# Degree counting and source-block one-hots in the early stages: unrolled turns, a ScalarE helper, and one shared scratch carver

A Trainium2 kernel in raw Bass, reviewed for correctness before it was run.

## The reference

~~~python
import numpy as np
import jax
import jax.numpy as jnp
def _softmax(x, axis=-1):
    return jax.nn.softmax(x, axis=axis)
def _gelu(x):
    return jax.nn.gelu(x, approximate=True)
def _silu(x):
    return jax.nn.silu(x)
def _sigmoid(x):
    return jax.nn.sigmoid(x)
def _layernorm(x, axis=-1, eps=1e-05):
    m = jnp.mean(x, axis=axis, keepdims=True)
    v = jnp.var(x, axis=axis, keepdims=True)
    return (x - m) / jnp.sqrt(v + eps)
def _scatter_add(tgt, idx, src, axis=0):
    return tgt.at[idx].add(src)
def _segment_sum(src, seg, n):
    return jax.ops.segment_sum(src, seg, n)
kernel_name = 'mk_gnn_resnorm_d4_gnn_r32_e7ddc2'
def setup_inputs(seed: int=0):
    np.random.seed(seed)
    _w = jnp.asarray
    def _rec_inputs():
        import jax
        import jax.numpy as jnp
        _gk = jax.random.key(seed)
        x = -0.0001006 + 1 * jax.random.normal(jax.random.fold_in(_gk, 1), (3125, 96), jnp.float32)
        src = jax.random.randint(jax.random.fold_in(_gk, 2), (50000,), 0, 3125, jnp.int32)
        dst = jnp.minimum((3125 * jax.random.uniform(jax.random.fold_in(_gk, 3), (50000,)) ** 2.0).astype(jnp.int32), 99999)
        _o = jnp.argsort(dst, stable=True)
        src = src[_o]
        dst = dst[_o]
        edge_attr_32 = 0.000196303 + 1.00016 * jax.random.normal(jax.random.fold_in(_gk, 12), (50000, 32), jnp.float32)
        edge_weight = jax.random.uniform(jax.random.fold_in(_gk, 14), (50000,), jnp.float32, 0.0, 0.999998)
        return (x, src, dst, edge_attr_32, edge_weight)
    x, src, dst, edge_attr_32, edge_weight = _rec_inputs()
    def _L0_gnn_setup():
        import jax, jax.numpy as jnp
        import numpy as np
        K = 16
        ALPHA = 0.1
        key = jax.random.key(seed)
        k1, k2 = jax.random.split(key)
        N, E, D = (50000, 25000, 96)
        x = jax.random.normal(k1, (N, D), dtype=jnp.float32)
        edge_index = jax.random.randint(k2, (2, E), 0, N, dtype=jnp.int64)
        return {'x': x, 'edge_index': edge_index}
    _L0_gnn_all = _L0_gnn_setup()
    _L0_gnn_in = {k: v for k, v in _L0_gnn_all.items() if k in ()}
    del _L0_gnn_all
    def _L1_gnn_setup():
        import jax, jax.numpy as jnp
        import numpy as np
        N_NODES = 50000
        N_EDGES = 25000
        D = 96
        DEPTH = 2
        key = jax.random.key(seed)
        ks = jax.random.split(key, 8)
        scale = 1.0 / np.sqrt(D)
        x = jax.random.normal(ks[0], (N_NODES, D), dtype=jnp.float32)
        W0 = jax.random.normal(ks[1], (DEPTH, D, D), dtype=jnp.float32) * scale
        b0 = jnp.zeros((DEPTH, D), dtype=jnp.float32)
        W1 = jax.random.normal(ks[2], (DEPTH, D, D), dtype=jnp.float32) * scale
        b1 = jnp.zeros((DEPTH, D), dtype=jnp.float32)
        W2 = jax.random.normal(ks[3], (DEPTH, 2 * D, D), dtype=jnp.float32) * (1.0 / np.sqrt(2 * D))
        b2 = jnp.zeros((DEPTH, D), dtype=jnp.float32)
        edge_src = jax.random.randint(ks[4], (N_EDGES,), 0, N_NODES, dtype=jnp.int64 if jax.config.jax_enable_x64 else jnp.int32)
        edge_dst = jnp.sort(jax.random.randint(ks[5], (N_EDGES,), 0, N_NODES, dtype=jnp.int64 if jax.config.jax_enable_x64 else jnp.int32))
        return {'x': x, 'W0': W0, 'b0': b0, 'W1': W1, 'b1': b1, 'W2': W2, 'b2': b2, 'edge_src': edge_src, 'edge_dst': edge_dst}
    _L1_gnn_all = _L1_gnn_setup()
    _L1_gnn_in = {k: v for k, v in _L1_gnn_all.items() if k in ('W0', 'b0', 'W1', 'b1', 'W2', 'b2')}
    del _L1_gnn_all
    def _L2_gnn_setup():
        import jax, jax.numpy as jnp
        import numpy as np
        N_NODES = 50000
        N_EDGES = 25000
        D_FEAT = 96
        key = jax.random.key(seed)
        k1, k2, k3 = jax.random.split(key, 3)
        X = jax.random.normal(k1, (N_NODES, D_FEAT), dtype=jnp.float32)
        edge_index = jax.random.randint(k2, (2, N_EDGES), 0, N_NODES, dtype=jnp.int64)
        edge_weight = jax.random.uniform(k3, (N_EDGES,), dtype=jnp.float32)
        return {'X': X, 'edge_index': edge_index, 'edge_weight': edge_weight}
    _L2_gnn_all = _L2_gnn_setup()
    _L2_gnn_in = {k: v for k, v in _L2_gnn_all.items() if k in ()}
    del _L2_gnn_all
    def _L3_gnn_setup():
        import jax, jax.numpy as jnp
        import numpy as np
        N, E = (50000, 25000)
        DIN = DOUT = 96
        DE = 32
        def _egnn_conv(x, src, dst, edge_attr, W_msg, W_edge, W_root, b):
            msg = x[src] @ W_msg + edge_attr @ W_edge
            agg = jax.ops.segment_max(msg, dst, num_segments=x.shape[0])
            agg = jnp.where(jnp.isneginf(agg), 0.0, agg)
            return agg + x @ W_root + b
        key = jax.random.key(seed)
        ks = jax.random.split(key, 10)
        rn = lambda k, sh, sc: jax.random.normal(k, sh, jnp.float32) * sc
        return {'X': rn(ks[0], (N, DIN), 1.0), 'edge_index': jax.random.randint(ks[1], (2, E), 0, N, jnp.int32), 'edge_attr': rn(ks[2], (E, DE), 1.0), 'W1_msg': rn(ks[3], (DIN, DOUT), DIN ** (-0.5)), 'W1_edge': rn(ks[4], (DE, DOUT), DE ** (-0.5)), 'W1_root': rn(ks[5], (DIN, DOUT), DIN ** (-0.5)), 'b1': jnp.zeros((DOUT,), jnp.float32), 'W2_msg': rn(ks[6], (DOUT, DOUT), DOUT ** (-0.5)), 'W2_edge': rn(ks[7], (DE, DOUT), DE ** (-0.5)), 'W2_root': rn(ks[8], (DOUT, DOUT), DOUT ** (-0.5)), 'b2': jnp.zeros((DOUT,), jnp.float32)}
    _L3_gnn_all = _L3_gnn_setup()
    _L3_gnn_in = {k: v for k, v in _L3_gnn_all.items() if k in ('W1_msg', 'W1_edge', 'W1_root', 'b1', 'W2_msg', 'W2_edge', 'W2_root', 'b2')}
    del _L3_gnn_all
    return {'x': x, 'src': src, 'dst': dst, 'edge_attr_32': edge_attr_32, 'edge_weight': edge_weight, 'L1_gnn_W0': _L1_gnn_in['W0'], 'L1_gnn_b0': _L1_gnn_in['b0'], 'L1_gnn_W1': _L1_gnn_in['W1'], 'L1_gnn_b1': _L1_gnn_in['b1'], 'L1_gnn_W2': _L1_gnn_in['W2'], 'L1_gnn_b2': _L1_gnn_in['b2'], 'L3_gnn_W1_msg': _L3_gnn_in['W1_msg'], 'L3_gnn_W1_edge': _L3_gnn_in['W1_edge'], 'L3_gnn_W1_root': _L3_gnn_in['W1_root'], 'L3_gnn_b1': _L3_gnn_in['b1'], 'L3_gnn_W2_msg': _L3_gnn_in['W2_msg'], 'L3_gnn_W2_edge': _L3_gnn_in['W2_edge'], 'L3_gnn_W2_root': _L3_gnn_in['W2_root'], 'L3_gnn_b2': _L3_gnn_in['b2']}
def reference(x, src, dst, edge_attr_32, edge_weight, L1_gnn_W0, L1_gnn_b0, L1_gnn_W1, L1_gnn_b1, L1_gnn_W2, L1_gnn_b2, L3_gnn_W1_msg, L3_gnn_W1_edge, L3_gnn_W1_root, L3_gnn_b1, L3_gnn_W2_msg, L3_gnn_W2_edge, L3_gnn_W2_root, L3_gnn_b2):
    import jax
    import jax.numpy as jnp
    def _L0_gnn_ref(x, edge_index):
        import jax, jax.numpy as jnp
        import numpy as np
        K = 16
        ALPHA = 0.1
        N = x.shape[0]
        loop = jnp.arange(N, dtype=edge_index.dtype)
        row = jnp.concatenate([edge_index[0], loop])
        col = jnp.concatenate([edge_index[1], loop])
        deg = jax.ops.segment_sum(jnp.ones_like(col, dtype=x.dtype), col, num_segments=N)
        deg_inv_sqrt = jnp.where(deg > 0, jax.lax.rsqrt(jnp.maximum(deg, 1e-30)), 0.0)
        norm = (deg_inv_sqrt[row] * deg_inv_sqrt[col])[:, None]
        h = x
        for _ in range(K):
            h_neighbors = jax.ops.segment_sum(norm * h[row], col, num_segments=N)
            h = (1.0 - ALPHA) * h_neighbors + ALPHA * x
        return h
    def _L1_gnn_ref(x, W0, b0, W1, b1, W2, b2, edge_src, edge_dst):
        import jax, jax.numpy as jnp
        import numpy as np
        N_NODES = 50000
        N_EDGES = 25000
        D = 96
        DEPTH = 2
        n = x.shape[0]
        depth = W0.shape[0]
        for i in range(depth):
            h_self = x @ W1[i] + b1[i]
            h_nb = x @ W0[i] + b0[i]
            agg = jax.ops.segment_sum(h_nb[edge_src], edge_dst, num_segments=n)
            x = jnp.concatenate([h_self, agg], axis=-1) @ W2[i] + b2[i]
            x = x / jnp.std(x, axis=-1, ddof=1, keepdims=True)
        return x
    def _L2_gnn_ref(X, edge_index, edge_weight):
        import jax, jax.numpy as jnp
        import numpy as np
        N_NODES = 50000
        N_EDGES = 25000
        D_FEAT = 96
        dst, src = (edge_index[0], edge_index[1])
        messages = edge_weight[:, None] * X[src]
        out = jax.ops.segment_sum(messages, dst, num_segments=X.shape[0])
        return out
    def _L3_gnn_ref(X, edge_index, edge_attr, W1_msg, W1_edge, W1_root, b1, W2_msg, W2_edge, W2_root, b2):
        import jax, jax.numpy as jnp
        import numpy as np
        N, E = (50000, 25000)
        DIN = DOUT = 96
        DE = 32
        def _egnn_conv(x, src, dst, edge_attr, W_msg, W_edge, W_root, b):
            msg = x[src] @ W_msg + edge_attr @ W_edge
            agg = jax.ops.segment_max(msg, dst, num_segments=x.shape[0])
            agg = jnp.where(jnp.isneginf(agg), 0.0, agg)
            return agg + x @ W_root + b
        src, dst = (edge_index[0], edge_index[1])
        c1 = jax.nn.leaky_relu(_egnn_conv(X, src, dst, edge_attr, W1_msg, W1_edge, W1_root, b1))
        c2 = jax.nn.leaky_relu(_egnn_conv(c1, src, dst, edge_attr, W2_msg, W2_edge, W2_root, b2))
        return c2
    edge_index = jnp.stack([src, dst])
    x = _layernorm(x + _L0_gnn_ref(x, edge_index), axis=-1)
    x = _layernorm(x + _L1_gnn_ref(x, L1_gnn_W0, L1_gnn_b0, L1_gnn_W1, L1_gnn_b1, L1_gnn_W2, L1_gnn_b2, src, dst), axis=-1)
    x = _layernorm(x + _L2_gnn_ref(x, edge_index, edge_weight), axis=-1)
    x = _layernorm(x + _L3_gnn_ref(x, edge_index, edge_attr_32, L3_gnn_W1_msg, L3_gnn_W1_edge, L3_gnn_W1_root, L3_gnn_b1, L3_gnn_W2_msg, L3_gnn_W2_edge, L3_gnn_W2_root, L3_gnn_b2), axis=-1)
    return x
_drawn_inputs = setup_inputs
def setup_inputs(seed=0):
    import zlib
    import numpy as np
    out = dict(_drawn_inputs(seed))
    spreads = {'L1_gnn_b0': (0.0, 0.1),
     'L1_gnn_b1': (0.0, 0.1),
     'L1_gnn_b2': (0.0, 0.1),
     'L3_gnn_b1': (0.0, 0.1),
     'L3_gnn_b2': (0.0, 0.1)}
    factors = {}
    for name, (base, spread) in spreads.items():
        noise = np.random.default_rng([zlib.crc32(name.encode()), seed]).standard_normal(out[name].shape)
        drawn = base * np.exp(spread * noise) if base else spread * noise
        out[name] = jnp.asarray(drawn.astype(out[name].dtype))
    for name, factor in factors.items():
        out[name] = (out[name] * factor).astype(out[name].dtype)
    return out
~~~

## The kernel before

This version passed the check below.

Parts that the change does not touch are left out, as marked.

~~~python
from contextlib import ExitStack, contextmanager
import concourse.bass as bass
from concourse import mybir
F32 = mybir.dt.float32
F16 = mybir.dt.float16
I32 = mybir.dt.int32
ALU = mybir.AluOpType
ACT = mybir.ActivationFunctionType
AX = mybir.AxisListType
RMAX = bass.bass_isa.ReduceOp.max
P = 128
N, D, E, DE = 3125, 96, 50000, 32
NB = -(-N // P)
NP = NB * P
T = -(-E // P)
EP = T * P
W = 8
NW = -(-N // W)
SLOTS = -(-(T + NW) // 16) * 16
SG = -(-(SLOTS + 8) // P)
BT = -(-(T + NB) // 16) * 16
TG = -(-BT // P)
KEYS = NB * W
STEPS, ALPHA = 16, 0.1
GROUP = 4
GROUPS = [(a, min(GROUP, NB - a)) for a in range(0, NB, GROUP)]
NG = len(GROUPS)
ENDS = 5
HALF = (9, 8)
TURN = sum(HALF)
assert T % TURN == 0
EPS = 1e-5
BIG = 1.0e30
@contextmanager
def stage(nc, tag):
    used = []
    def sem(name):
        used.append(nc.alloc_semaphore(f"{name}_{tag}"))
# ... lines 39 to 45 left out
class Chain:
    def __init__(self, eng, sem):
        self.eng, self.sem, self.n = eng, sem, 0
    def __call__(self, ins):
        self.n += 1
        ins.then_inc(self.sem, 1)
        self.eng.wait_ge(self.sem, self.n)
def carver(at):
    flat, at_byte = at[:].rearrange("p i n -> p (i n)"), [0]
    def take(name, shape, dtype):
# ... lines 56 to 64 left out
    return take
def bc_mid(ap, n):
    return ap.unsqueeze(1).to_broadcast([ap.shape[0], n, ap.shape[1]])
def blocks_of(ap):
    return ap.rearrange("p (i f) -> p i f", f=D)
def bc_last(ap, n):
    return ap.unsqueeze(2).to_broadcast([ap.shape[0], ap.shape[1], n])
def square_root(nc, act, m, n, x):
# ... lines 73 to 90 left out
def scale_by_deviation(nc, v, do, m, out, t, n):
    nc.vector.tensor_scalar(m.st2[:], m.st2[:], 1.0 / D, EPS, ALU.mult, ALU.add).then_inc(m.var_ready, 1)
    inverse_root(nc, v, do, m, n, m.st2[:])
    do(nc.vector.tensor_tensor(out[:], t[:], bc_last(m.st2[:], D), ALU.mult))
def scale_of(nc, do, m, big, scale, unscale):
    k = m.ki
    do(nc.vector.tensor_scalar(k[:, 0:1], big.bitcast(I32), 23, None, ALU.logical_shift_right))
    do(nc.vector.tensor_copy(m.kf[:], k[:, 0:1]))
    do(nc.vector.tensor_scalar(m.kf[:], m.kf[:], 40.0, None, ALU.max))
    do(nc.vector.tensor_scalar(m.kg[:], m.kf[:], -1.0, 254.0 + 13.0, ALU.mult, ALU.add))
    do(nc.vector.tensor_copy(k[:, 0:1], m.kg[:]))
    do(nc.vector.tensor_scalar(scale.bitcast(I32), k[:, 0:1], 23, None, ALU.logical_shift_left))
    do(nc.vector.tensor_scalar(m.kg[:], m.kf[:], 13.0, None, ALU.subtract))
    do(nc.vector.tensor_copy(k[:, 0:1], m.kg[:]))
    do(nc.vector.tensor_scalar(unscale.bitcast(I32), k[:, 0:1], 23, None, ALU.logical_shift_left))
def prepare(nc, m, d):
    with stage(nc, "prepare") as (c, sem):
        sb = carver(m.at)
        dsti = sb("dsti", [P, T], I32)
        rowi = sb("rowi", [P, 256], I32)
        coli = sb("coli", [P, 1], I32)
        lo16, hi16 = sb("lo16", [P, T], F16), sb("hi16", [P, T], F16)
        inti = sb("inti", [P, T], I32)
        onehi = sb("onehi", [P, T * NB], F16)
        onelo = sb("onelo", [P, TURN, P], F16)
        zero16 = sb("zero16", [P, P], F16)
        totincl = sb("totincl", [P, NB], F32)
        srow = sb("srow", [P, 16 * NB], F32)
        sint = sb("sint", [P, 16 * NB], I32)
        first, ceil = sb("first", [P, NW], F32), sb("ceil", [P, NW], F32)
        firsti = sb("firsti", [P, NW + 1], I32)
        cnt, pos, dlt = sb("cnt", [P, NW], F32), sb("pos", [P, NW], F32), sb("dlt", [P, NW], F32)
        junk = sb("junk", [P, NW], F32)
        jcol, bsum, tsum = sb("jcol", [P, SG], F32), sb("bsum", [P, SG], F32), sb("tsum", [P, SG], F32)
        jcoli = sb("jcoli", [P, SG], I32)
        b8 = sb("b8", [P, SG], F32)
        b8i, ti = sb("b8i", [P, SG], I32), sb("ti", [P, SG], I32)
        dg, sg = sb("dg", [P, SG, P], I32), sb("sg", [P, SG, P], I32)
        rel, ok = sb("rel", [P, SG, P], F32), sb("ok", [P, SG, P], F32)
        hi8, lof = sb("hi8", [P, SG, P], F32), sb("lof", [P, SG, P], F32)
        edges, nodes = sem("edges_loaded"), sem("x_loaded")
        iotas, consts, chain = sem("iotas"), sem("constants"), sem("vector_chain")
        lows, free = sem("low_onehots"), sem("low_buffer_free")
        zeroed, counted = sem("psum_zeroed"), sem("degrees_counted")
        degs, prefixed, ptrs = sem("degrees"), sem("prefixes"), sem("row_pointers")
        stored, read = sem("pointers_stored"), sem("pointers_read")
        slots, rows, offs = sem("slot_rows"), sem("slot_edges"), sem("offsets_stored")
        offr, keys, turned = sem("offsets_read"), sem("slot_keys"), sem("keys_turned")
        b = c.enter_context(nc.Block())
        @b.sync
        def _(sp):
            sp.dma_start(dsti[:], d.dst_s).then_inc(edges, 16)
            sp.dma_start(m.x[:], d.x.rearrange("(i p) f -> p i f", p=P)).then_inc(nodes, 16)
            sp.wait_ge(ptrs, 1)
            sp.dma_start(d.ptr.rearrange("(i q) -> q i", q=16), m.rowptr[0:P:8, :], allow_slow_non_contiguous=True).then_inc(stored, 16)
            sp.wait_ge(stored, 16)
            sp.dma_start(srow[:], d.ptr.rearrange("(a n) -> a n", a=1).to_broadcast([P, 16 * NB])).then_inc(read, 16)
            sp.wait_ge(slots, 1)
            sp.dma_start(d.off.rearrange("(g p) -> p g", p=P), b8i[:], allow_slow_non_contiguous=True).then_inc(offs, 16)
            sp.wait_ge(offs, 16)
            sp.dma_start(m.off[:], d.off.rearrange("(a n) -> a n", a=1)).then_inc(offr, 16)
            sp.wait_ge(nodes, 16)
            sp.wait_ge(offr, 16)
        @b.gpsimd
        def _(g):
# ... lines 156 to 159 left out
            for k in range(SG):
                nc.gpsimd.indirect_dma_start(dg[:, k, :], None, d.dst_rows,
                                             bass.IndirectOffsetOnAxis(ti[:, k:k + 1], 0)).then_inc(rows, 16)
                nc.gpsimd.indirect_dma_start(sg[:, k, :], None, d.src_rows,
                                             bass.IndirectOffsetOnAxis(ti[:, k:k + 1], 0)).then_inc(rows, 16)
            g.wait_ge(rows, 32 * SG)
        @b.vector
        def _(v):
# ... lines 168 to 172 left out
            do(nc.vector.tensor_copy(jcol[:], jcoli[:]))
            do(nc.vector.tensor_scalar(m.ident[:], m.row[:, 0:P], m.col[:], None, ALU.is_equal))
            do(nc.vector.tensor_scalar(m.ident16[:], m.row[:, 0:P], m.col[:], None, ALU.is_equal))
            do(nc.vector.tensor_scalar(m.upper[:], m.row[:, 0:P], m.col[:], None, ALU.is_gt))
            do(nc.vector.tensor_scalar(m.neglow16[:], m.row[:, 0:P], m.col[:], -1.0, ALU.is_le, ALU.mult))
# ... lines 178 to 180 left out
            do(nc.vector.memset(m.padcol[:], 0.0))
            do(nc.vector.tensor_scalar(m.padcol[:, NB - 1:NB], m.col[:], float(N - (NB - 1) * P), None, ALU.is_ge))
            v.wait_ge(edges, 16)
            do(nc.vector.tensor_scalar(inti[:], dsti[:], 7, None, ALU.logical_shift_right))
            do(nc.vector.tensor_copy(hi16[:], inti[:]))
            do(nc.vector.tensor_scalar(inti[:], dsti[:], P - 1, None, ALU.bitwise_and))
            do(nc.vector.tensor_copy(lo16[:], inti[:]))
            do(nc.vector.tensor_tensor(onehi[:].rearrange("p (t i) -> p t i", i=NB), bc_last(hi16[:], NB),
                                       bc_mid(m.row16[:, 0:NB], T), ALU.is_equal))
            with v.Fori(0, T // TURN) as k:
                for h, (a, n) in enumerate(((0, HALF[0]), (HALF[0], HALF[1]))):
                    v.wait_ge(free, 2 * k + h + 1)
                    nc.vector.tensor_tensor(onelo[:, a:a + n, :], bc_last(lo16[:, bass.ds(k * TURN + a, n)], P),
                                            bc_mid(m.row16[:, 0:P], n), ALU.is_equal).then_inc(lows, 1)
            v.wait_ge(counted, 1)
            do(nc.vector.tensor_copy(m.deg[:], m.ps[:, 0, 0:NB]))
            nc.vector.tensor_scalar(m.dinv[:], m.deg[:], 1.0, None, ALU.add).then_inc(m.var_ready, 1)
            inverse_root(nc, v, do, m, 1, m.dinv[:])
            v.sem_inc(degs, 1)
            v.wait_ge(prefixed, 1)
            do(nc.vector.tensor_tensor_scan(totincl[:], m.ones[:, 0:NB], m.ps[:, 2, 0:NB], 0.0, ALU.mult, ALU.add))
            do(nc.vector.tensor_tensor(totincl[:], totincl[:], m.ps[:, 2, 0:NB], ALU.subtract))
            nc.vector.tensor_tensor(m.rowptr[:], totincl[:], m.ps[:, 1, 0:NB], ALU.add).then_inc(ptrs, 1)
            v.wait_ge(read, 16)
            do(nc.vector.tensor_copy(sint[:], srow[:]))
            do(nc.vector.tensor_scalar(firsti[:, 0:NW], sint[:, 0:NW], 7, None, ALU.logical_shift_right))
            do(nc.vector.tensor_copy(first[:], firsti[:, 0:NW]))
            do(nc.vector.tensor_scalar(srow[:], srow[:], float(P - 1), None, ALU.add))
            do(nc.vector.tensor_copy(sint[:], srow[:]))
            do(nc.vector.tensor_scalar(firsti[:, 0:NW], sint[:, 1:NW + 1], 7, None, ALU.logical_shift_right))
            do(nc.vector.tensor_copy(ceil[:], firsti[:, 0:NW]))
            do(nc.vector.tensor_tensor(cnt[:], ceil[:], first[:], ALU.subtract))
            do(nc.vector.tensor_scalar(cnt[:], cnt[:], 1.0, None, ALU.max))
            do(nc.vector.memset(junk[:], 1.0))
            do(nc.vector.tensor_tensor_scan(pos[:], junk[:], cnt[:], 0.0, ALU.mult, ALU.add))
            do(nc.vector.tensor_tensor(pos[:], pos[:], cnt[:], ALU.subtract))
            do(nc.vector.tensor_tensor(first[:], first[:], pos[:], ALU.subtract))
            do(nc.vector.tensor_copy(dlt[:], first[:]))
            do(nc.vector.tensor_tensor(dlt[:, 1:NW], first[:, 1:NW], first[:, 0:NW - 1], ALU.subtract))
            for k in range(SG):
                do(nc.vector.tensor_scalar(junk[:], pos[:], jcol[:, k:k + 1], 0.0, ALU.is_le, ALU.add,
                                           accum_out=bsum[:, k:k + 1]))
                do(nc.vector.scalar_tensor_tensor(junk[:], pos[:], jcol[:, k:k + 1], dlt[:], ALU.is_le, ALU.mult,
                                                  accum_out=tsum[:, k:k + 1]))
            do(nc.vector.tensor_tensor(tsum[:], tsum[:], jcol[:], ALU.add))
            do(nc.vector.tensor_scalar(tsum[:], tsum[:], float(T), None, ALU.min))
            do(nc.vector.tensor_scalar(b8[:], bsum[:], float(W), -float(W), ALU.mult, ALU.add))
            do(nc.vector.tensor_copy(b8i[:], b8[:]))
            nc.vector.tensor_copy(ti[:], tsum[:]).then_inc(slots, 1)
            v.wait_ge(rows, 32 * SG)
            do(nc.vector.tensor_copy(rel[:], dg[:]))
            do(nc.vector.tensor_tensor(rel[:], rel[:], bc_last(b8[:], P), ALU.subtract))
            do(nc.vector.tensor_scalar(ok[:], rel[:], 0.0, None, ALU.is_ge))
            do(nc.vector.scalar_tensor_tensor(ok[:], rel[:], float(W), ok[:], ALU.is_lt, ALU.mult))
            do(nc.vector.tensor_scalar(dg[:], sg[:], 7, 3, ALU.logical_shift_right, ALU.logical_shift_left))
            do(nc.vector.tensor_copy(hi8[:], dg[:]))
            do(nc.vector.scalar_tensor_tensor(rel[:], rel[:], 1.0, hi8[:], ALU.add, ALU.add))
            do(nc.vector.tensor_tensor(rel[:], rel[:], ok[:], ALU.mult))
            do(nc.vector.tensor_scalar(rel[:], rel[:], -1.0, None, ALU.add))
            do(nc.vector.tensor_scalar(dg[:], sg[:], P - 1, None, ALU.bitwise_and))
            nc.vector.tensor_copy(lof[:], dg[:]).then_inc(keys, 1)
            v.wait_ge(turned, 1)
            do(nc.vector.tensor_copy(m.keyT[:], m.ps[:, 4:6, :].rearrange("p a b -> p (a b)")[:, 0:SG * P]))
            do(nc.vector.tensor_copy(m.lowT[:], m.ps[:, 6:8, :].rearrange("p a b -> p (a b)")[:, 0:SG * P]))
        @b.scalar
        def _(a):
            square_root(nc, a, m, 1, m.dinv[:])
        @b.tensor
        def _(pe):
            pe.wait_ge(consts, 1)
            nc.tensor.matmul(m.ps[:, 0, 0:NB], zero16[:], zero16[:, 0:NB], start=True, stop=False,
                             skip_group_check=True).then_inc(zeroed, 1)
            pe.wait_ge(zeroed, 1)
            pe.sem_inc(free, 2)
            with pe.Fori(0, T // TURN) as k:
                for h, (a, n) in enumerate(((0, HALF[0]), (HALF[0], HALF[1]))):
                    pe.wait_ge(lows, 2 * k + h + 1)
                    for j in range(a, a + n):
                        mm = nc.tensor.matmul(m.ps[:, 0, 0:NB], onelo[:, j, :],
                                              onehi[:, bass.ds((k * TURN + j) * NB, NB)],
                                              start=False, stop=False, skip_group_check=True)
                    mm.then_inc(free, 1)
            pe.wait_ge(free, 2 + 2 * (T // TURN))
            pe.sem_inc(counted, 1)
            pe.wait_ge(degs, 1)
            nc.tensor.matmul(m.ps[:, 1, 0:NB], m.upper[:], m.deg[:], start=True, stop=True)
            nc.tensor.matmul(m.ps[:, 2, 0:NB], m.ones[:], m.deg[:], start=True, stop=True).then_inc(prefixed, 1)
            pe.wait_ge(keys, 1)
            for k in range(SG):
# ... lines 270 to 272 left out
def build_counts(nc, m, d):
    with stage(nc, "build") as (c, sem):
        sb = lambda n, s, t: c.enter_context(nc.sbuf_tensor(n, s, t))
        RING, LEAD, PER, PAIRS = 8, 4, 16, 4
# ... lines 277 to 284 left out
        def _(g):
            nc.gpsimd.memset(m.at[:, NB // 2:NB, :], 0.0).then_inc(cleared, 1)
        @b.scalar
        def _(a):
            for n in range(SLOTS // 2):
# ... lines 290 to 292 left out
                nc.scalar.activation(counts[:, n % PAIRS, :, :],
                                     m.ps[:, n % 8, :].rearrange("p (a k) -> p a k", a=2)[:, :, 0:KEYS],
                                     ACT.Copy).then_inc(copied, 1)
        @b.vector
        def _(v):
            nc.vector.memset(m.at[:, 0:NB // 2, :], 0.0).then_inc(cleared, 1)
            def onehots(s):
                if s >= RING:
# ... lines 301 to 303 left out
                nc.vector.tensor_scalar(oneplace[:, s % RING, :], m.row16[:, 0:P], m.lowT[:, s:s + 1], None,
                                        ALU.is_equal).then_inc(onehot, 1)
            for s in range(LEAD):
                onehots(s)
# ... lines 308 to 322 left out
        def _(pe):
            for s in range(SLOTS):
                pe.wait_ge(onehot, s + 1)
                if s >= 16 and s % 2 == 0:
                    pe.wait_ge(copied, s // 2 - 8 + 1)
                nc.tensor.matmul(m.ps[:, s // 2 % 8, 256 * (s % 2):256 * (s % 2) + KEYS], oneplace[:, s % RING, :],
                                 onekey[:, s % RING, :], start=True, stop=True).then_inc(product, 1)
def bucket_ranks(nc, m, d):
    with stage(nc, "ranks") as (c, sem):
        sb = carver(m.at)
        inti, hii = sb("inti", [P, T], I32), sb("hii", [P, T], I32)
        dsti, srci = sb("dsti", [P, T], I32), sb("srci", [P, T], I32)
        w, rec = sb("w", [P, T], F32), sb("rec", [P, T, 4], I32)
        hi = sb("hi", [P, T], F16)
        onehi = sb("onehi", [P, NB, T], F16)
        mask = sb("mask", [P, 2, T], I32)
        run, acc, tmp = sb("run", [P, 2, T], F32), sb("acc", [P, T], F32), sb("tmp", [P, T], F32)
        one = sb("one_row", [P, T], F32)
        cnt, tiles, base = sb("cnt", [P, NB], F32), sb("tiles", [P, NB], F32), sb("base", [P, NB], F32)
        cnti = sb("cnti", [P, NB], I32)
        rank = sb("rank", [P, T], I32)
        zeros = sb("zeros", [P, BT * 4 // 16], I32)
        chain, counted, summed = sem("rank_chain"), sem("row_counts"), sem("count_sums")
        cleared, tabz = sem("zeros_made"), sem("table_cleared")
        ld, made, stored = sem("edges_loaded"), sem("records_made"), sem("records_stored")
        b = c.enter_context(nc.Block())
        @b.sync
        def _(sp):
            sp.dma_start(srci[:], d.src_s).then_inc(ld, 16)
            sp.dma_start(dsti[:], d.dst_s).then_inc(ld, 16)
            sp.dma_start(w[:], d.w_s).then_inc(ld, 16)
            sp.wait_ge(cleared, 1)
            for q in range(16):
                n = BT * 4 // 16
                sp.dma_start(d.table.rearrange("(p t) c -> p (t c)", p=P)[:, q * n:(q + 1) * n], zeros[:]).then_inc(tabz, 16)
            sp.wait_ge(made, 1)
            sp.dma_start(d.rec, rec[:]).then_inc(stored, 16)
            sp.wait_ge(tabz, 256)
            sp.wait_ge(stored, 16)
        @b.vector
        def _(v):
            do = Chain(v, chain)
            nc.vector.memset(zeros[:], 0).then_inc(cleared, 1)
            do(nc.vector.memset(one[:], 1.0))
            v.wait_ge(ld, 48)
            do(nc.vector.tensor_scalar(hii[:], srci[:], 7, None, ALU.logical_shift_right))
            do(nc.vector.tensor_copy(hi[:], hii[:]))
            for i in range(NB):
                ins = nc.vector.tensor_scalar(onehi[:, i, :], hi[:], float(i), 0.0, ALU.is_equal, ALU.add,
                                              accum_out=cnt[:, i:i + 1])
            ins.then_inc(counted, 1)
            v.wait_ge(counted, 1)
            do(nc.vector.tensor_scalar(inti[:], srci[:], P - 1, None, ALU.bitwise_and))
            nc.vector.tensor_copy(rec[:, :, 0:1], dsti[:].unsqueeze(2))
            nc.vector.tensor_copy(rec[:, :, 1:2], inti[:].unsqueeze(2))
            do(nc.vector.tensor_copy(rec[:, :, 2:3], w[:].bitcast(I32).unsqueeze(2)))
            v.wait_ge(summed, 1)
            do(nc.vector.tensor_scalar(tiles[:], m.ps[:, 1, 0:NB], float(P - 1), None, ALU.add))
            do(nc.vector.tensor_copy(cnti[:], tiles[:]))
            do(nc.vector.tensor_scalar(cnti[:], cnti[:], 7, None, ALU.logical_shift_right))
            do(nc.vector.tensor_copy(tiles[:], cnti[:]))
            do(nc.vector.tensor_tensor_scan(base[:], one[:, 0:NB], tiles[:], 0.0, ALU.mult, ALU.add))
            do(nc.vector.tensor_tensor(base[:], base[:], tiles[:], ALU.subtract))
            do(nc.vector.tensor_copy(m.first_tile[:], base[:]))
            do(nc.vector.tensor_scalar(base[:], base[:], float(P), -1.0, ALU.mult, ALU.add))
            do(nc.vector.tensor_tensor(base[:], base[:], m.ps[:, 0, 0:NB], ALU.add))
            for i in range(NB + 1):
                if i < NB:
                    nc.vector.tensor_scalar(mask[:, i % 2, :], hii[:], float(i), None, ALU.is_equal)
                if i >= 1:
                    do(nc.vector.copy_predicated(acc[:], mask[:, (i - 1) % 2, :], run[:, (i - 1) % 2, :]))
                if i < NB:
                    do(nc.vector.tensor_tensor_scan(run[:, i % 2, :], one[:], onehi[:, i, :], base[:, i:i + 1],
                                                    ALU.mult, ALU.add))
            do(nc.vector.tensor_copy(rank[:], acc[:]))
            do(nc.vector.tensor_scalar(inti[:], rank[:], 7, None, ALU.logical_shift_right))
            do(nc.vector.tensor_scalar(hii[:], rank[:], P - 1, None, ALU.bitwise_and))
            do(nc.vector.tensor_copy(tmp[:], inti[:]))
            do(nc.vector.tensor_copy(acc[:], hii[:]))
            do(nc.vector.scalar_tensor_tensor(acc[:], acc[:], float(BT), tmp[:], ALU.mult, ALU.add))
            nc.vector.tensor_copy(rec[:, :, 3:4], acc[:].unsqueeze(2)).then_inc(made, 1)
        @b.tensor
        def _(pe):
            pe.wait_ge(counted, 1)
            nc.tensor.matmul(m.ps[:, 0, 0:NB], m.upper[:], cnt[:], start=True, stop=True)
            nc.tensor.matmul(m.ps[:, 1, 0:NB], m.ones[:], cnt[:], start=True, stop=True).then_inc(summed, 1)
def count_product(nc, m, parts, blk, bank, before=None):
    for s in range(NB):
        if before:
            before(s)
        mm = nc.tensor.matmul(m.ps[:, bank, 0:2 * D], m.at[:, s, blk * P:(blk + 1) * P], parts[:, s, :],
                              start=(s == 0), stop=(s == NB - 1))
    return mm
def appnp(nc, m, d):
    with stage(nc, "l0") as (c, sem):
        sb = lambda n, s, t: c.enter_context(nc.sbuf_tensor(n, s, t))
        parts = sb("parts", [P, 2, NB, 2 * D], F16)
        g0 = sb("g0", [P, NB, D], F32)
        coef = sb("coef", [P, NB], F32)
# ... lines 422 to 432 left out
        NBK = 5
# ... lines 434 to 450 left out
        def _(sp):
            for h, n in enumerate(HALF):
                sp.dma_start(recs[:, h, 0:n, :], d.rec[:, h * HALF[0]:h * HALF[0] + n, :]).then_inc(staged[h], 16)
            with sp.Fori(1, T // TURN) as k:
                for h, n in enumerate(HALF):
                    sp.wait_ge(scat[h], 16 * n * k)
                    sp.dma_start(recs[:, h, 0:n, :], d.rec[:, bass.ds(k * TURN + h * HALF[0], n), :]).then_inc(staged[h], 16)
        @b.vector
        def _(v):
# ... lines 460 to 499 left out
        def _(pe):
            pe.sem_inc(taken, NBK)
            with pe.Fori(0, STEPS // 2) as k:
                for r in range(2 * NB):
                    pe.wait_ge(taken, 2 * NB * k + (r + 1))
                    before = (lambda s: pe.wait_ge(ready, 2 * NB * k + (r + s + 1))) if r % NB == 0 else None
                    count_product(nc, m, parts[:, r // NB], r % NB, r % NBK, before).then_inc(prod, 1)
def sage(nc, m, d, layer):
    with stage(nc, f"l1_{layer}") as (c, sem):
        sb = lambda n, s, t: c.enter_context(nc.sbuf_tensor(n + f"_{layer}", s, t))
# ... lines 510 to 543 left out
        def _(a):
            for g in range(NG + 1):
                if g < NG:
                    n = GROUPS[g][1] * P
                    a.wait_ge(turned, g + 1)
                    if g >= 2:
                        a.wait_ge(nbd, g - 1)
                    nc.scalar.activation(xT[:, g % 2, 0:n], m.ps[0:D, g % 2, 0:n], ACT.Copy).then_inc(xcp, 1)
                if g >= 1:
                    q, n = g - 1, GROUPS[g - 1][1] * P
# ... lines 554 to 560 left out
            for i in range(NB):
                a.wait_ge(aggt, i + 1)
                if i >= 2:
                    a.wait_ge(outb, i - 1)
                nc.scalar.activation(aggT[:, i % 2, :], m.ps[0:D, 4 + i % 2, 0:P], ACT.Copy).then_inc(aggtc, 1)
            square_root(nc, a, m, 3 + layer, m.st2[:])
            if layer == 1:
                square_root(nc, a, m, 5, m.st2[:])
        @b.vector
        def _(v):
# ... lines 571 to 576 left out
            for g in range(NG + 1):
                if g < NG:
                    a, n = GROUPS[g]
                    v.wait_ge(nbd, g + 1)
                    nc.vector.tensor_tensor(nb[:, a:a + n, :], blocks_of(m.ps[:, 2 + g % 2, 0:n * D]),
                                            bc_mid(b0[:], n), ALU.add).then_inc(nbc, 1)
                if g >= 1:
                    q, (a, n) = g - 1, GROUPS[g - 1]
                    v.wait_ge(outd, q + 1)
                    nc.vector.tensor_tensor(y[:, a:a + n, :], blocks_of(m.ps[:, 6 + q % 2, 0:n * D]),
                                            bc_mid(b2[:], n), ALU.add).then_inc(outc, 1)
            v.wait_ge(nbc, NG)
            v.wait_ge(outc, NG)
# ... lines 590 to 674 left out
def weighted_sum(nc, m, d):
    with stage(nc, "l2") as (c, sem):
        sb = lambda n, s, t: c.enter_context(nc.sbuf_tensor(n, s, t))
        R = 16
# ... lines 679 to 703 left out
        def _(sp):
            sp.dma_start(tab[:], d.table.rearrange("(p t) c -> p t c", p=P)).then_inc(loaded, 16)
            sp.dma_start(dsti[:], d.dst_s).then_inc(eld, 16)
            sp.wait_ge(z, 1)
            sp.dma_start(prev[1:P, :], d.dst_s[0:P - 1, T - 1:T], allow_slow_non_contiguous=True).then_inc(ld, 16)
            sp.dma_start(d.xt.rearrange("(p i) f -> p i f", p=P), m.x[:]).then_inc(xst, 16)
            sp.wait_ge(xst, 16)
        @b.gpsimd
        def _(g):
            g.wait_ge(split, 1)
            g.wait_ge(xst, 16)
            for t in range(BT):
                if t >= R:
                    g.wait_ge(prod, R + t - R + 1)
                nc.gpsimd.indirect_dma_start(rows[:, t % R, :], None, d.xt,
                                             bass.IndirectOffsetOnAxis(targets[:, t:t + 1], 0)).then_inc(got[t % R], 16)
        @b.vector
        def _(v):
# ... lines 722 to 738 left out
            do(ins)
            nc.vector.tensor_scalar(tblock[:], tblock[:], float(D), -float(D), ALU.mult, ALU.add).then_inc(tiled, 1)
            v.wait_ge(eld, 16)
            do(nc.vector.tensor_copy(dstf[:], dsti[:]))
            do(nc.vector.memset(m.brk[:], 0.0))
            do(nc.vector.tensor_tensor(m.brk[:, 1:T], dstf[:, 1:T], dstf[:, 0:T - 1], ALU.not_equal))
            do(nc.vector.tensor_scalar(m.brk[:], m.brk[:], -BIG, None, ALU.mult))
            v.wait_ge(ld, 16)
            do(nc.vector.tensor_copy(prevf[:], prev[:]))
            do(nc.vector.tensor_tensor(cont[:], dstf[:, 0:1], prevf[:], ALU.is_equal))
# ... lines 749 to 797 left out
        def _(a):
            a.wait_ge(ld, 16)
            a.dma_start(m.srci[:], d.src_s).then_inc(wl, 16)
            for k in range(2):
                a.dma_start(m.wmr[:, k, 0:D], d.Wmsg[k]).then_inc(wl, 16)
# ... lines 803 to 824 left out
class TableSems:
    def __init__(self, sem):
        self.turned, self.xcp = sem("x_turned"), sem("xT_copied")
        self.yd, self.yc = sem("y_product"), sem("y_copied")
def table_products(nc, pe, m, q, x, w, base, ready=None):
    for g in range(NG + 1):
        if g < NG:
# ... lines 832 to 834 left out
            if g >= 2:
                pe.wait_ge(q.xcp, base + g - 1)
            for j in range(n):
                tr = nc.tensor.transpose(m.ps[0:D, 5 + g % 2, j * P:(j + 1) * P], x[:, a + j, :], m.ident[:])
            tr.then_inc(q.turned, 1)
        if g >= 1:
            p, (a, n) = g - 1, GROUPS[g - 1]
            pe.wait_ge(q.xcp, base + p + 1)
            if p >= 2:
                pe.wait_ge(q.yc, base + p - 1)
            for j in range(n):
                mm = nc.tensor.matmul(m.ps[:, p % 2, j * D:(j + 1) * D], m.xT[:, (a + j) * P:(a + j + 1) * P], w,
                                      start=True, stop=True)
            mm.then_inc(q.yd, 1)
def table_turned(nc, a_, m, q, base):
    for g, (a, n) in enumerate(GROUPS):
        a_.wait_ge(q.turned, base + g + 1)
        nc.scalar.activation(m.xT[:, a * P:(a + n) * P], m.ps[0:D, 5 + g % 2, 0:n * P], ACT.Copy).then_inc(q.xcp, 1)
def table_copy(nc, v, m, q, base, g):
    a, n = GROUPS[g]
    v.wait_ge(q.yd, base + g + 1)
    nc.vector.tensor_copy(m.ytab[:, a:a + n, :], blocks_of(m.ps[:, g % 2, 0:n * D])).then_inc(q.yc, 1)
def table_store(sp, m, d, q, yst, base):
    for g, (a, n) in enumerate(GROUPS):
        sp.wait_ge(q.yc, base + g + 1)
        sp.dma_start(d.yt.rearrange("(i p) f -> p i f", p=P)[:, a:a + n, :], m.ytab[:, a:a + n, :]).then_inc(yst, 16)
def edge_conv(nc, m, d, layer, out):
    with stage(nc, f"conv_{layer}") as (c, sem):
        sb = lambda n, s, t: c.enter_context(nc.sbuf_tensor(n + f"_c{layer}", s, t))
# ... lines 864 to 882 left out
        TN = T // TURN
        spans = ((0, HALF[0]), (HALF[0], HALF[1]))
        NBK = 6
        @b.sync
        def _(sp):
            if layer == 0:
                table_store(sp, m, d, q, yst, 0)
            with sp.Fori(0, TN) as k:
                for h, (a, n) in enumerate(spans):
                    sp.wait_ge(msg, TURN * k + a + n)
                    sp.dma_start(ea[:, a:a + n, :], d.eaT[:, bass.ds(k * TURN + a, n), :]).then_inc(eal[h], 16)
            if layer == 0:
                table_store(sp, m, d, q, yst, NG)
# ... lines 896 to 901 left out
        def _(g):
            if layer == 0:
                g.wait_ge(yst, 16 * NG)
            for t in range(T):
                if t >= TURN:
                    g.wait_ge(msg, TURN + t - TURN + 1)
                nc.gpsimd.indirect_dma_start(rows[:, t % TURN, :], None, d.yt,
                                             bass.IndirectOffsetOnAxis(m.srci[:, t:t + 1], 0)).then_inc(got[t % TURN], 16)
            for r in rst:
                g.wait_ge(r, 16 * TN + 16)
            for i in range(NB):
                nc.gpsimd.indirect_dma_start(rg[:, i, :], None, d.run,
                                             bass.IndirectOffsetOnAxis(m.endi[:, i:i + 1], 0)).then_inc(rgd[i // ENDS], 16)
            for r in rgd:
                g.wait_ge(r, 16 * ENDS)
        @b.scalar
        def _(a_):
            if layer == 0:
                table_turned(nc, a_, m, q, 0)
                nc.scalar.activation(qrep[:], bc_last(m.last_stream[:], P), ACT.Copy).then_inc(spread, 1)
            rdram = d.run.rearrange("(p t) f -> p t f", t=T)
            a_.wait_ge(runz, 1)
            for h, (a, n) in enumerate(spans):
                a_.dma_start(rdram[:, a:a + n, :], run[:, a:a + n, :]).then_inc(rst[h], 16)
            with a_.Fori(0, TN) as k:
                for h, (a, n) in enumerate(spans):
                    a_.wait_ge(ran, TURN * k + (a + n + TURN))
                    a_.wait_ge(rst[h], 16 * k + 16)
                    a_.dma_start(rdram[:, bass.ds(k * TURN + a, n), :], run[:, a:a + n, :]).then_inc(rst[h], 16)
            for r in rst:
                a_.wait_ge(r, 16 * TN + 16)
# ... lines 933 to 937 left out
        def _(v):
# ... lines 939 to 943 left out
            for g, (a, n) in enumerate(GROUPS):
                v.wait_ge(rd, g + 1)
                nc.vector.tensor_tensor(root[:, a:a + n, :], blocks_of(m.ps[:, 2 + g % 2, 0:n * D]),
                                        bc_mid(m.bias[:, layer, :], n), ALU.add).then_inc(rc, 1)
            if layer == 0:
                for g, (a, n) in enumerate(GROUPS):
                    v.wait_ge(ends, g + 1)
                    nc.vector.tensor_scalar(m.sel[:, a * P:(a + n) * P], m.ps[:, 4 + g % 4, 0:n * P], m.col[:], None,
                                            ALU.is_equal).then_inc(seld, 1)
            v.wait_ge(runz, 1)
            v.sem_inc(ran, TURN)
# ... lines 955 to 1002 left out
        def _(pe):
# ... lines 1004 to 1012 left out
            if layer == 0:
                pe.wait_ge(q.yc, NG)
                pe.wait_ge(spread, 1)
                for g, (a, n) in enumerate(GROUPS):
                    if g >= 4:
# ... lines 1018 to 1048 left out
def program(nc, x, src_s, dst_s, w_s, src_rows, dst_rows, eaT, W0, b0, W1, b1, W2, b2,
            Wm1, We1, Wr1, c1, Wm2, We2, Wr2, c2, out):
    dram = lambda n, s, t: nc.dram_tensor(n, s, t).ap()
# ... lines 1052 to 1059 left out
    with ExitStack() as c:
        sb = lambda n, s, t: c.enter_context(nc.sbuf_tensor(n, s, t))
        m = Names()
        m.ps = c.enter_context(nc.psum_tensor("ps", [P, 8, 512], F32))
        m.x = sb("x_sb", [P, NB, D], F32)
        m.row, m.row16, m.col = sb("row", [P, 256], F32), sb("row16", [P, 256], F16), sb("col", [P, 1], F32)
        m.ident, m.ident16 = sb("ident", [P, P], F32), sb("ident16", [P, P], F16)
        m.upper, m.neglow16 = sb("upper", [P, P], F32), sb("neglow16", [P, P], F16)
        m.ones, m.ones16 = sb("ones", [P, P], F32), sb("ones16", [P, P], F16)
        m.deg, m.dinv, m.rowptr = sb("deg", [P, NB], F32), sb("dinv", [P, NB], F32), sb("rowptr", [P, NB], F32)
        m.padcol = sb("padcol", [P, NB], F32)
        m.sd, m.nt = sb("sd", [P, NB], F32), sb("nt", [P, NB], F32)
        m.var_ready, m.root_done = c.enter_context(nc.semaphore("variances")), c.enter_context(nc.semaphore("roots"))
        m.st1, m.st2 = sb("st1", [P, NB], F32), sb("st2", [P, NB], F32)
        m.ki, m.kf, m.kg = sb("ki", [P, 1], I32), sb("kf", [P, 1], F32), sb("kg", [P, 1], F32)
        m.first_tile, m.bucket = sb("first_tile", [P, NB], F32), sb("bucket", [1, BT], I32)
        with ExitStack() as with_at:
            m.at = with_at.enter_context(nc.sbuf_tensor("at", [P, NB, NP], F16))
            with ExitStack() as k:
                m.keyT = k.enter_context(nc.sbuf_tensor("keyT", [P, SG * P], F32))
                m.lowT = k.enter_context(nc.sbuf_tensor("lowT", [P, SG * P], F32))
                m.off = k.enter_context(nc.sbuf_tensor("off_sb", [1, SG * P], I32))
                prepare(nc, m, d)
                bucket_ranks(nc, m, d)
                build_counts(nc, m, d)
            appnp(nc, m, d)
            m.y = with_at.enter_context(nc.sbuf_tensor("y_sb", [P, NB, D], F32))
            sage(nc, m, d, 0)
            sage(nc, m, d, 1)
        m.y = sb("y2_sb", [P, NB, D], F32)
        m.srci = sb("srci_sb", [P, T], I32)
        m.brk = sb("brk", [P, T], F32)
        m.mrow = sb("mrow", [D, P], F32)
# ... lines 1093 to 1102 left out
def kernel(x, src, dst, edge_attr_32, edge_weight, L1_gnn_W0, L1_gnn_b0, L1_gnn_W1, L1_gnn_b1, L1_gnn_W2,
# ... lines 1104 to 1126 left out
    for name, a in arrays.items():
        a = np.ascontiguousarray(a)
        feeds["in_" + name] = a
        args.append(nc.dram_tensor("in_" + name, a.shape, mybir.dt.from_np(a.dtype), kind="ExternalInput").ap())
    args.append(nc.dram_tensor("out", (NP, D), F32, kind="ExternalOutput").ap())
# ... lines 1132 to 1135 left out
~~~

## The change

The change shortens the two setup stages. The degree loop is unrolled, and ScalarE now spreads the low indices of each turn's second half into a dense buffer, `places`, so that VectorE compares two dense fp16 operands there. The source load, the shift to source blocks and the 25 block one-hots with their counts move from `bucket_ranks` into `prepare`, where they fill VectorE's wait for the slot gathers. To carry those results over, both stages take scratch from one carver, `m.early`, instead of each starting again at the head of `m.at`.

~~~diff
--- before.py
+++ after.py
@@ -104,9 +104,9 @@
     do(nc.vector.tensor_copy(k[:, 0:1], m.kg[:]))
     do(nc.vector.tensor_scalar(unscale.bitcast(I32), k[:, 0:1], 23, None, ALU.logical_shift_left))
 def prepare(nc, m, d):
     with stage(nc, "prepare") as (c, sem):
-        sb = carver(m.at)
+        sb = m.early
         dsti = sb("dsti", [P, T], I32)
         rowi = sb("rowi", [P, 256], I32)
         coli = sb("coli", [P, 1], I32)
         lo16, hi16 = sb("lo16", [P, T], F16), sb("hi16", [P, T], F16)
@@ -122,16 +122,19 @@
         cnt, pos, dlt = sb("cnt", [P, NW], F32), sb("pos", [P, NW], F32), sb("dlt", [P, NW], F32)
         junk = sb("junk", [P, NW], F32)
         jcol, bsum, tsum = sb("jcol", [P, SG], F32), sb("bsum", [P, SG], F32), sb("tsum", [P, SG], F32)
         jcoli = sb("jcoli", [P, SG], I32)
+        srchi16 = sb("src_hi", [P, T], F16)
+        places = sb("places", [P, HALF[1], P], F16)
+        spread, srcs = sem("places_spread"), sem("sources_loaded")
         b8 = sb("b8", [P, SG], F32)
         b8i, ti = sb("b8i", [P, SG], I32), sb("ti", [P, SG], I32)
         dg, sg = sb("dg", [P, SG, P], I32), sb("sg", [P, SG, P], I32)
         rel, ok = sb("rel", [P, SG, P], F32), sb("ok", [P, SG, P], F32)
         hi8, lof = sb("hi8", [P, SG, P], F32), sb("lof", [P, SG, P], F32)
         edges, nodes = sem("edges_loaded"), sem("x_loaded")
         iotas, consts, chain = sem("iotas"), sem("constants"), sem("vector_chain")
-        lows, free = sem("low_onehots"), sem("low_buffer_free")
+        lows, free, lowr = sem("low_onehots"), sem("low_buffer_free"), sem("places_found")
         zeroed, counted = sem("psum_zeroed"), sem("degrees_counted")
         degs, prefixed, ptrs = sem("degrees"), sem("prefixes"), sem("row_pointers")
         stored, read = sem("pointers_stored"), sem("pointers_read")
         slots, rows, offs = sem("slot_rows"), sem("slot_edges"), sem("offsets_stored")
@@ -139,8 +142,9 @@
         b = c.enter_context(nc.Block())
         @b.sync
         def _(sp):
             sp.dma_start(dsti[:], d.dst_s).then_inc(edges, 16)
+            sp.dma_start(m.src_early[:], d.src_s).then_inc(srcs, 16)
             sp.dma_start(m.x[:], d.x.rearrange("(i p) f -> p i f", p=P)).then_inc(nodes, 16)
             sp.wait_ge(ptrs, 1)
             sp.dma_start(d.ptr.rearrange("(i q) -> q i", q=16), m.rowptr[0:P:8, :], allow_slow_non_contiguous=True).then_inc(stored, 16)
             sp.wait_ge(stored, 16)
@@ -186,13 +190,19 @@
             do(nc.vector.tensor_scalar(inti[:], dsti[:], P - 1, None, ALU.bitwise_and))
             do(nc.vector.tensor_copy(lo16[:], inti[:]))
             do(nc.vector.tensor_tensor(onehi[:].rearrange("p (t i) -> p t i", i=NB), bc_last(hi16[:], NB),
                                        bc_mid(m.row16[:, 0:NB], T), ALU.is_equal))
-            with v.Fori(0, T // TURN) as k:
+            v.sem_inc(lowr, 1)
+            for k in range(T // TURN):
                 for h, (a, n) in enumerate(((0, HALF[0]), (HALF[0], HALF[1]))):
                     v.wait_ge(free, 2 * k + h + 1)
-                    nc.vector.tensor_tensor(onelo[:, a:a + n, :], bc_last(lo16[:, bass.ds(k * TURN + a, n)], P),
-                                            bc_mid(m.row16[:, 0:P], n), ALU.is_equal).then_inc(lows, 1)
+                    if h == 0:
+                        places_of = bc_last(lo16[:, k * TURN:k * TURN + n], P)
+                    else:
+                        v.wait_ge(spread, k + 1)
+                        places_of = places[:]
+                    nc.vector.tensor_tensor(onelo[:, a:a + n, :], places_of, bc_mid(m.row16[:, 0:P], n),
+                                            ALU.is_equal).then_inc(lows, 1)
             v.wait_ge(counted, 1)
             do(nc.vector.tensor_copy(m.deg[:], m.ps[:, 0, 0:NB]))
             nc.vector.tensor_scalar(m.dinv[:], m.deg[:], 1.0, None, ALU.add).then_inc(m.var_ready, 1)
             inverse_root(nc, v, do, m, 1, m.dinv[:])
@@ -226,8 +236,15 @@
             do(nc.vector.tensor_scalar(tsum[:], tsum[:], float(T), None, ALU.min))
             do(nc.vector.tensor_scalar(b8[:], bsum[:], float(W), -float(W), ALU.mult, ALU.add))
             do(nc.vector.tensor_copy(b8i[:], b8[:]))
             nc.vector.tensor_copy(ti[:], tsum[:]).then_inc(slots, 1)
+            v.wait_ge(srcs, 16)
+            do(nc.vector.tensor_scalar(m.srchi[:], m.src_early[:], 7, None, ALU.logical_shift_right))
+            do(nc.vector.tensor_copy(srchi16[:], m.srchi[:]))
+            for i in range(NB):
+                ins = nc.vector.tensor_scalar(m.src_blocks[:, i, :], srchi16[:], float(i), 0.0, ALU.is_equal, ALU.add,
+                                              accum_out=m.row_counts[:, i:i + 1])
+            do(ins)
             v.wait_ge(rows, 32 * SG)
             do(nc.vector.tensor_copy(rel[:], dg[:]))
             do(nc.vector.tensor_tensor(rel[:], rel[:], bc_last(b8[:], P), ALU.subtract))
             do(nc.vector.tensor_scalar(ok[:], rel[:], 0.0, None, ALU.is_ge))
@@ -243,22 +260,28 @@
             do(nc.vector.tensor_copy(m.keyT[:], m.ps[:, 4:6, :].rearrange("p a b -> p (a b)")[:, 0:SG * P]))
             do(nc.vector.tensor_copy(m.lowT[:], m.ps[:, 6:8, :].rearrange("p a b -> p (a b)")[:, 0:SG * P]))
         @b.scalar
         def _(a):
+            a.wait_ge(lowr, 1)
+            for k in range(T // TURN):
+                if k >= 1:
+                    a.wait_ge(lows, 2 * k)
+                nc.scalar.activation(places[:], bc_last(lo16[:, k * TURN + HALF[0]:(k + 1) * TURN], P),
+                                     ACT.Copy).then_inc(spread, 1)
             square_root(nc, a, m, 1, m.dinv[:])
         @b.tensor
         def _(pe):
             pe.wait_ge(consts, 1)
             nc.tensor.matmul(m.ps[:, 0, 0:NB], zero16[:], zero16[:, 0:NB], start=True, stop=False,
                              skip_group_check=True).then_inc(zeroed, 1)
             pe.wait_ge(zeroed, 1)
             pe.sem_inc(free, 2)
-            with pe.Fori(0, T // TURN) as k:
+            for k in range(T // TURN):
                 for h, (a, n) in enumerate(((0, HALF[0]), (HALF[0], HALF[1]))):
                     pe.wait_ge(lows, 2 * k + h + 1)
                     for j in range(a, a + n):
                         mm = nc.tensor.matmul(m.ps[:, 0, 0:NB], onelo[:, j, :],
-                                              onehi[:, bass.ds((k * TURN + j) * NB, NB)],
+                                              onehi[:, (k * TURN + j) * NB:(k * TURN + j + 1) * NB],
                                               start=False, stop=False, skip_group_check=True)
                     mm.then_inc(free, 1)
             pe.wait_ge(free, 2 + 2 * (T // TURN))
             pe.sem_inc(counted, 1)
@@ -328,28 +351,25 @@
                 nc.tensor.matmul(m.ps[:, s // 2 % 8, 256 * (s % 2):256 * (s % 2) + KEYS], oneplace[:, s % RING, :],
                                  onekey[:, s % RING, :], start=True, stop=True).then_inc(product, 1)
 def bucket_ranks(nc, m, d):
     with stage(nc, "ranks") as (c, sem):
-        sb = carver(m.at)
-        inti, hii = sb("inti", [P, T], I32), sb("hii", [P, T], I32)
-        dsti, srci = sb("dsti", [P, T], I32), sb("srci", [P, T], I32)
+        sb = m.early
+        inti, hii, onehi, cnt, srci = sb("inti2", [P, T], I32), m.srchi, m.src_blocks, m.row_counts, m.src_early
+        dsti = sb("dsti2", [P, T], I32)
         w, rec = sb("w", [P, T], F32), sb("rec", [P, T, 4], I32)
-        hi = sb("hi", [P, T], F16)
-        onehi = sb("onehi", [P, NB, T], F16)
         mask = sb("mask", [P, 2, T], I32)
         run, acc, tmp = sb("run", [P, 2, T], F32), sb("acc", [P, T], F32), sb("tmp", [P, T], F32)
         one = sb("one_row", [P, T], F32)
-        cnt, tiles, base = sb("cnt", [P, NB], F32), sb("tiles", [P, NB], F32), sb("base", [P, NB], F32)
+        tiles, base = sb("tiles", [P, NB], F32), sb("base", [P, NB], F32)
         cnti = sb("cnti", [P, NB], I32)
         rank = sb("rank", [P, T], I32)
         zeros = sb("zeros", [P, BT * 4 // 16], I32)
-        chain, counted, summed = sem("rank_chain"), sem("row_counts"), sem("count_sums")
+        chain, summed = sem("rank_chain"), sem("count_sums")
         cleared, tabz = sem("zeros_made"), sem("table_cleared")
         ld, made, stored = sem("edges_loaded"), sem("records_made"), sem("records_stored")
         b = c.enter_context(nc.Block())
         @b.sync
         def _(sp):
-            sp.dma_start(srci[:], d.src_s).then_inc(ld, 16)
             sp.dma_start(dsti[:], d.dst_s).then_inc(ld, 16)
             sp.dma_start(w[:], d.w_s).then_inc(ld, 16)
             sp.wait_ge(cleared, 1)
             for q in range(16):
@@ -363,16 +383,9 @@
         def _(v):
             do = Chain(v, chain)
             nc.vector.memset(zeros[:], 0).then_inc(cleared, 1)
             do(nc.vector.memset(one[:], 1.0))
-            v.wait_ge(ld, 48)
-            do(nc.vector.tensor_scalar(hii[:], srci[:], 7, None, ALU.logical_shift_right))
-            do(nc.vector.tensor_copy(hi[:], hii[:]))
-            for i in range(NB):
-                ins = nc.vector.tensor_scalar(onehi[:, i, :], hi[:], float(i), 0.0, ALU.is_equal, ALU.add,
-                                              accum_out=cnt[:, i:i + 1])
-            ins.then_inc(counted, 1)
-            v.wait_ge(counted, 1)
+            v.wait_ge(ld, 32)
             do(nc.vector.tensor_scalar(inti[:], srci[:], P - 1, None, ALU.bitwise_and))
             nc.vector.tensor_copy(rec[:, :, 0:1], dsti[:].unsqueeze(2))
             nc.vector.tensor_copy(rec[:, :, 1:2], inti[:].unsqueeze(2))
             do(nc.vector.tensor_copy(rec[:, :, 2:3], w[:].bitcast(I32).unsqueeze(2)))
@@ -402,9 +415,8 @@
             do(nc.vector.scalar_tensor_tensor(acc[:], acc[:], float(BT), tmp[:], ALU.mult, ALU.add))
             nc.vector.tensor_copy(rec[:, :, 3:4], acc[:].unsqueeze(2)).then_inc(made, 1)
         @b.tensor
         def _(pe):
-            pe.wait_ge(counted, 1)
             nc.tensor.matmul(m.ps[:, 0, 0:NB], m.upper[:], cnt[:], start=True, stop=True)
             nc.tensor.matmul(m.ps[:, 1, 0:NB], m.ones[:], cnt[:], start=True, stop=True).then_inc(summed, 1)
 def count_product(nc, m, parts, blk, bank, before=None):
     for s in range(NB):
@@ -1078,8 +1090,11 @@
             with ExitStack() as k:
                 m.keyT = k.enter_context(nc.sbuf_tensor("keyT", [P, SG * P], F32))
                 m.lowT = k.enter_context(nc.sbuf_tensor("lowT", [P, SG * P], F32))
                 m.off = k.enter_context(nc.sbuf_tensor("off_sb", [1, SG * P], I32))
+                m.early = carver(m.at)
+                m.src_early, m.srchi = m.early("src", [P, T], I32), m.early("src_hi_i", [P, T], I32)
+                m.src_blocks, m.row_counts = m.early("src_blocks", [P, NB, T], F16), m.early("row_counts", [P, NB], F32)
                 prepare(nc, m, d)
                 bucket_ranks(nc, m, d)
                 build_counts(nc, m, d)
             appnp(nc, m, d)
~~~

## The check

The check is the build for the chip, then a run in the instruction-level simulator with its race detector on. The run must end, and the outputs must be finite and agree with the reference within bounds. The ways it can end:

A. it passes
B. a data race: two accesses to the same memory (SBUF, PSUM or DRAM) that nothing orders, a PSUM bank conflict among them
C. a semaphore race: a wait that different increments can meet, or an increment or clear that is not ordered with a wait and can change what the wait sees
D. deadlock or hang: instructions wait on each other for ever, whether the build finds the cycle, the simulator stops, or the run times out
E. NaN or inf turns up in an output or on the way
F. wrong values: finite, but they differ from the reference by more than the check allows
G. a read of memory that was never written or still holds another tile's data, or an access out of bounds
H. the build refuses the kernel: no space, an operand or instruction that the hardware rules do not allow, or a check of the builder such as low-precision accumulation
I. the chip stops the program with an error

## The review, before the run

**Space.** `m.at` holds 25·3200·2 = 160000 bytes per partition. The shared tensors take 22778, `prepare` about 68660 and `bucket_ranks` about 24176. The total is near 115600, so nothing overlaps even with padding. `src_blocks` is 19550 bytes, which leaves the fp32 `row_counts` off a 4-byte boundary unless the carver aligns. The old `prepare` already put fp32 `totincl` after a 19550-byte `onehi`, so the carver must align.

**`places`.** ScalarE writes it and VectorE reads it.
- RAW: activation k increments `spread` to k+1, and VectorE has `v.wait_ge(spread, k + 1)`.
- WAR: before overwriting, ScalarE has `a.wait_ge(lows, 2 * k)`. Turn k-1's second half raises `lows` to exactly 2k.
- The same chain orders activation k after activation k-1.
- Totals over 23 turns are 23 for `spread` and 46 for `lows`. There is no cycle, because ScalarE at turn k needs only VectorE's turn k-1.
- The last slice ends at 23·17 = 391 = T, and its width is 8 = `HALF[1]`.

**`lo16` into ScalarE.** Its write is chained with `do`, and `v.sem_inc(lowr, 1)` follows. This is the accepted pattern of `v.sem_inc(degs, 1)`. Afterwards both engines only read it.

**`onelo` and `free`.** PE starts `free` at 2 and adds one per half. VectorE's wait for 2k+h+1 is the same half's previous use. The final wait is 2 + 46 = 48. Unrolling changes no value, and the `onehi` slice is the old one with static bounds.

**`square_root` on ScalarE.** It runs after the 23 copies. VectorE signals `var_ready` only after the counting ends, so the order matches. Copy is in every activation table set, according to the Trainium skill's "ScalarE: Activation LUTs".

**Source work in `prepare`.** The DMA increments `srcs` and VectorE waits for 16. The shift and fp16 copy are chained. The 25 one-hots write disjoint slices, and `do(ins)` waits on the last. The old code relied on the same in-order completion through `counted`. `dg` and `sg`, which the gathers are filling, are untouched until `rows` reaches 224.

**PE without `counted`.** PE reads `row_counts` at once in `bucket_ranks`. The stage boundary must order this. The old version already needed such a barrier, because its `srci` load overwrote scratch that PE and VectorE had used in `prepare`. VectorE's reads of PSUM banks 0 and 1 also lie before the boundary. `ld` now receives two DMAs, and the wait is 32.

**Numerics.** Indices 0 to 127 and blocks 0 to 24 are exact in fp16. Counts still accumulate in fp32.

**Least trusted: `acc` in `bucket_ranks`.** It has no memset and is filled only by `copy_predicated(acc[:], mask..., run...)`.
- Before, it sat near byte 40664, over `pos` and `dlt` of `prepare`, so it held finite stale data.
- Now it lies near byte 108600, in part of `m.at` that nothing has written, so it starts as NaN.
- Each position is copied once if every source block is in 0..24. Padding sources must also be below 3200, because `m.srci` gathers directly from `d.yt`. After 25 passes no NaN remains, and the first ordinary read, `tensor_copy(rank[:], acc[:])`, comes later.
- The risk is a simulator that treats the predicated destination as a read, or that checks the whole destination after the first partial copy. If writes are masked, this is clean.

Other newly placed buffers (`run`, `mask`, `rec`, `rank`, `zeros`) are fully written before they are read.

A 0.70, B 0.05, C 0.02, D 0.02, E 0.08, F 0.03, G 0.07, H 0.02, I 0.01

Forecast: A

## The result

The version passed the check.

## Which parts matter

Each of these was run through the same check:

- the change without its part at lines 341 to 351 (from `cnt, tiles, base = sb("cnt", [P, NB], F32), sb("tiles", [P, NB], F32),`) of the kernel before: read memory that it had not written, or went out of bounds ("RuntimeError: Attempt to read data for sbuf tensor at (id: 29) accessed memory that's uninitialized")

## Why

The version passed. One run with a part left out shows one part that the new layout depends on.

**The counts handed across stages.** `prepare` now writes the per-block counts through `accum_out=m.row_counts[:, i:i + 1]`. `bucket_ranks` reaches them by rebinding names: `inti, hii, onehi, cnt, srci = sb("inti2", [P, T], I32), m.srchi, m.src_blocks, m.row_counts, m.src_early`. For this to hold, the later line must no longer carve a `cnt`, and the change cuts it to `tiles, base = ...`.

The run without lines 341 to 351 restores `cnt, tiles, base = sb("cnt", [P, NB], F32), ...`. That rebinds `cnt` to fresh scratch that nothing writes. PE, which no longer waits on `counted`, multiplies it at once in `m.upper[:], cnt[:]`. The run ended with "accessed memory that's uninitialized" on the tensor `at`.

The message names no instruction. The same restored lines also load `srci` again, so `ld` gets three DMAs against `v.wait_ge(ld, 32)`, and `w` could be read before it lands. The `cnt` read is bad under any timing and stands first, so it is the likelier one.

**PE without a wait.** VectorE ends the 25 one-hots with `do(ins)`, which waits for the last, and only then goes on to the rest of `prepare`. The boundary between the stages does the rest. Its code is left out above, but the earlier version already reused `m.at` from its head in both stages, which needs such a boundary. The run passed with the race detector on.

**`places`.** ScalarE writes it, then `v.wait_ge(spread, k + 1)` lets VectorE read it. ScalarE overwrites it only after `a.wait_ge(lows, 2 * k)`. Turns 0 to k-1 raise `lows` by two each, so 2k includes the second half of turn k-1, the last reader. A wait for 2k - 1 would admit the overwrite after that turn's first half, while the second half may still read (not run).

**`free` and `lows`.** PE seeds `free` with 2 and adds 46 over 23 turns, which meets `pe.wait_ge(free, 2 + 2 * (T // TURN))`, or 48. VectorE's wait for 2k+h+1 equals the completion of the previous use of the same half.

**Scratch.** One carver means `prepare` and `bucket_ranks` no longer overlap, so `src_early`, `srchi`, `src_blocks` and `row_counts` survive. The sum is about 115600 of 160000 bytes per partition. `build_counts` clears `m.at` afterwards, when none of these is needed in the code shown. If `bucket_ranks` had kept `carver(m.at)`, its scratch would have started over `src_early` (not run).

**`acc`.** It has no memset, and now lies where `prepare` wrote nothing. If every source, padding included, lies below 3200 (the padding code is left out above), each element is selected in exactly one of the 25 `copy_predicated` passes, and the first ordinary read, `tensor_copy(rank[:], acc[:])`, follows them. The pass shows this is accepted. It does not show how the simulator marks the unselected elements of a predicated write.

## On a chip

The pass says nothing of time saved. The Trainium skill's "VectorE: DVE Perf Modes" asks for 16-bit operands with unit step for the packed two-per-cycle mode, which `places` offers and the `bc_last` operand of the first half does not, but nothing shown times either half of this loop on a chip. How a chip would treat a read of unwritten scratch, such as the one in the left-out run, is also not shown.

## The review in hindsight

The forecast was right. What decided it was working out both directions for `places` with real totals, and summing the carver to show that the shared tensors survive into `bucket_ranks`.

The review gave least trust to `acc`, on the ground that its new bytes were never written. The pass fits the review's argument that the 25 passes cover every element before the first ordinary read. The run without lines 341 to 351 agrees with its premise that scratch newly carved in `bucket_ranks` holds nothing.

One step was thin. It wrote "PE reads `row_counts` at once in `bucket_ranks`" and went straight to ordering, without tracing that the name `cnt` still means `m.row_counts` at the matmul. That depends on the shortened `tiles, base = ...` line, which belongs to the part whose absence failed. The review also counted "`ld` now receives two DMAs, and the wait is 32", which is the other thing that part keeps consistent.

## What to carry to other kernels

When a result moves to an earlier stage and the later stage picks it up by alias, follow each name from its binding to its last use, and make sure no later line allocates it anew. In the same change, recount the DMAs behind every semaphore whose loads moved. When two stages stop sharing the same bytes, list the buffers that have no full write of their own, since stale finite data may no longer stand under them.
